# A change to a kernel

A Trainium2 kernel in raw Bass. Each change is traced through the code before it is run; then its result is given, and at the end why.

## The inputs

The reference program's inputs, by name, type and shape:

~~~text
x: float32 [1250, 768]
src: int32 [20000]
dst: int32 [20000]
edge_type_8: int32 [20000]
edge_weight: float32 [20000]
L0_gnn_W1: float32 [768, 2048]
L0_gnn_att_src1: float32 [4, 512]
L0_gnn_att_dst1: float32 [4, 512]
L0_gnn_b1: float32 [2048]
L0_gnn_W2: float32 [2048, 768]
L0_gnn_att_src2: float32 [1, 768]
L0_gnn_att_dst2: float32 [1, 768]
L0_gnn_b2: float32 [768]
L1_gnn_W1: float32 [8, 768, 768]
L1_gnn_root1: float32 [768, 768]
L1_gnn_b1: float32 [768]
L1_gnn_W2: float32 [8, 768, 768]
L1_gnn_root2: float32 [768, 768]
L1_gnn_b2: float32 [768]
L2_gnn_Wd: float32 [768, 24]
L2_gnn_bd: float32 [24]
L2_gnn_Wu: float32 [24, 768]
L2_gnn_bu: float32 [768]
L2_gnn_W1: float32 [768, 256]
L2_gnn_b1: float32 [256]
L2_gnn_W2: float32 [256, 768]
L2_gnn_b2: float32 [768]
L3_gnn_W: float32 [64, 64]
L3_gnn_attn_l: float32 [1, 12, 64]
L3_gnn_attn_r: float32 [1, 12, 64]
L3_gnn_W_res: float32 [64, 64]
~~~

## The kernel

This version passes the check below. Parts that the changes do not touch are left out, as marked.

~~~python
from contextlib import ExitStack
import concourse.bass as bass
from concourse import mybir
F32 = mybir.dt.float32
F32R = mybir.dt.float32r
BF16 = mybir.dt.bfloat16
F16 = mybir.dt.float16
I32 = mybir.dt.int32
ALU = mybir.AluOpType
ACT = mybir.ActivationFunctionType
AX_X = mybir.AxisListType.X
P = 125
NEVER = 30000.0
class Chain:
    def __init__(self, eng, done):
        self.eng, self.done, self.base, self.k = eng, done, 0, 0
    def mark(self, ins):
        ins.then_inc(self.done, 1)
        self.k += 1
    def wait(self):
        self.eng.wait_ge(self.done, self.base + self.k)
    def __call__(self, ins):
        self.mark(ins)
        self.wait()
    def loop(self, i, per):
        self.before = self.base + self.k
        self.base, self.k = self.before + i * per, 0
    def end(self, trips, per):
        assert self.k == per, f"{self.k} signals an iteration, not {per}"
        self.base, self.k = self.before + trips * per, 0
def build(nc, a, out):
    N, D = a["x"].shape
    E, = a["src"].shape
    NT = N // P
    KD = D // 128
    HD = D // 2
    GT = 5
    ET = -(-E // 128)
    EP = ET + GT
    NG = -(-ET // GT)
    R = a["L1_gnn_W1"].shape[0]
    FULL = E // 128
    TAIL = E - FULL * 128
    ROWS1 = ET - 128
    assert TAIL and GT * NG <= EP
    U = 4
    WIN = 32
    NW = 4 * NT
    CT = 4 * WIN
    NB = 64 + NT
    FC = R + 4
    MOST = NW * -(-ET // U)
# ... lines 53 to 55 left out
    BOT = a["L2_gnn_Wd"].shape[1]
    G2 = a["L2_gnn_W1"].shape[1]
    KG2 = G2 // 128
    PRE = 4
    V3 = (H0 + 1) * NT
    PAIR = 2 * NT
    SLOPE = 0.2
    ABSENT = 1e30
    CEILING = 1e29
    TINY = 1e-16
    EPS = 1e-5
    PARTS = [(0, 4), (4, 4), (8, NT - 8)]
    with ExitStack() as ctx:
        def sb(name, shape, dt=F32):
            return ctx.enter_context(nc.sbuf_tensor(name, shape, dt))
        def sem(name):
            return ctx.enter_context(nc.semaphore(name))
        def dram(name, shape, dt=F32):
            return nc.dram_tensor(name, shape, dt).ap()
        bank = [ctx.enter_context(nc.psum_tensor(f"bank{i}", [128, 512], F32)) for i in range(8)]
# ... lines 76 to 84 left out
        WIN_RUN, WIN_SHIFT, TILE_RUN, TILE_SHIFT = 0, NW, 2 * NW, 2 * NW + 12
        edge = sb("edge", [128, 6, EP])
        DST, SRC, TYP, EW, REL_W, TMP = range(6)
# ... lines 88 to 99 left out
        REST = 26300
        XW = -(-KD * N // 16) * 16
        def placed(name, at, *shape, dt=F32R):
            n = 1
            for k in shape:
                n *= k
            assert at % 16 == 0
            with nc.sbuf_tensor(name + "_before", [128, at], F32), nc.sbuf_tensor(name, [128, n], dt) as t:
                v = t[:, :]
            names = "abcd"[:len(shape)]
            return v.rearrange(f"p ({' '.join(names)}) -> p {' '.join(names)}", **dict(zip(names, shape)))
# ... lines 111 to 113 left out
        HW = KD * HD
# ... lines 115 to 117 left out
        arena = sb("arena", [128, fixed + REST])
# ... lines 119 to 134 left out
        rest = fixed
        mask = cut(rest, NT, N, parts=P)
        at = rest + NT * N
        raw = cut(at, 4, 2, 128, dt=I32)
# ... lines 139 to 199 left out
        bias_row = cut(w_at + 6 * HW + 4 * HD, D, parts=P)
        assert w_at + 6 * HW + 4 * HD + D <= rest + REST
        wd = cut(rest, KD, BOT)
        wu = cut(rest + 256, D, parts=BOT)
        bd_col = cut(rest + 256 + D, 1, parts=BOT)
        bu_row = cut(rest + 260 + D, D, parts=P)
        tT = cut(rest + 260 + 2 * D, N, parts=BOT)
        gw1 = cut(rest + 260 + 2 * D + N, KD, G2)
        gb1_row = cut(rest + 260 + 2 * D + N + KD * G2, G2, parts=P)
        gcn_at = rest + 260 + 2 * D + N + KD * G2 + G2
        assert gcn_at <= w_at and GT * (D + 128) <= 6 * HW
        gw2 = cut(rest, KG2, D)
        zT = cut(rest + KG2 * D, KG2, N)
        gb2_row = cut(rest + KG2 * D + KG2 * N, D, parts=P)
        wadj = cut(w_at, NT, NT, CT, parts=P)
        agg1 = cut(gcn_at, NT, G2, parts=P)
        assert gcn_at + NT * G2 <= w_at
        assert NT * NT * CT <= 6 * HW
        at = w_at + 6 * HW
        xs = cut(at, NT, G2, parts=P)
        assert at + NT * G2 <= rest + REST, at + NT * G2 - rest
        agg2 = cut(2 * node, NT, G2, parts=P)
        mask_d = dram("mask_d", [N, N])
        inv_d = dram("inv_d", [N * R, 1])
        y_d = dram("y_d", [R * N, D])
        wadj_d = dram("wadj_d", [NT, P, NT * CT])
        dinv_d = dram("dinv_d", [N, 1])
        consts = sem("consts")
        phase_end, gate = sem("phase_end"), sem("gate")
        loaded = sem("loaded")
        dve_step = sem("dve_step")
        rows_ready, diag_ready, spans_spread = sem("rows_ready"), sem("diag_ready"), sem("spans_spread")
        reach_ready, table_made, table_ready = sem("reach_ready"), sem("table_made"), sem("table_ready")
        edges_turned, edges_taken = sem("edges_turned"), sem("edges_taken")
        hot_ready = [sem(f"hot_ready{i}") for i in range(U)]
        hot_used = [sem(f"hot_used{i}") for i in range(U)]
        window_counted, count_taken, weight_taken = sem("window_counted"), sem("count_taken"), sem("weight_taken")
        tile_turned, tile_taken = sem("tile_turned"), sem("tile_taken")
        wadj_stored, wadj_loaded = [sem(f"wadj_stored{i}") for i in range(2)], sem("wadj_loaded")
        inv_ready, inv_stored = sem("inv_ready"), sem("inv_stored")
        dinv_ready, dinv_stored, dinv_loaded = sem("dinv_ready"), sem("dinv_stored"), sem("dinv_loaded")
        pool_step, w_landed = sem("pool_step"), sem("w_landed")
        piece_made, piece_taken = sem("piece_made"), sem("piece_taken")
        score_masked, weight_made = sem("score_masked"), sem("weight_made")
        score_turned, turned_taken = sem("score_turned"), sem("turned_taken")
        agg_made, agg_taken = sem("agg_made"), sem("agg_taken")
        elu_in, elu_exp, hidden_ready = sem("elu_in"), sem("elu_exp"), sem("hidden_ready")
        hidden_turned, hT_ready, part_made, part_taken = sem("hidden_turned"), sem("hT_ready"), sem("part_made"), sem("part_taken")
        h_made, h_ready = sem("h_made"), sem("h_ready")
        diag_made, s_spread, s_row_ready = sem("diag_made"), sem("s_spread"), sem("s_row_ready")
        w3_cleared, w3_loaded, w3_turned, w3T_ready = sem("w3_cleared"), sem("w3_loaded"), sem("w3_turned"), sem("w3T_ready")
        iota_ready, bias_loaded = sem("iota_ready"), sem("bias_loaded")
        far_marked, ln_taken, own_shifted, own_ready = sem("far_marked"), sem("ln_taken"), sem("own_shifted"), sem("own_ready")
        acc_cleared, ln_shifted, own_counted, ln_out = sem("acc_cleared"), sem("ln_shifted"), sem("own_counted"), sem("ln_out")
        mask_stored, mask_loaded = sem("mask_stored"), sem("mask_loaded")
        f_made, f_taken, r_taken = sem("f_made"), sem("f_taken"), sem("r_taken")
        t_made, t_taken = sem("t_made"), sem("t_taken")
        w_in_loaded, w_out_loaded = sem("w_in_loaded"), sem("w_out_loaded")
        att_loaded, b1_loaded = sem("att_loaded"), sem("b1_loaded")
        x_loaded = [sem(f"x_loaded{i}") for i in range(2)]
        x_used = sem("x_used")
        bulk_loaded = sem("bulk_loaded")
        raw_loaded = [sem(f"raw_loaded{i}") for i in range(2)]
        w_ready, prod_made, prod_taken = sem("w_ready"), sem("prod_made"), sem("prod_taken")
        piece_high = sem("piece_high")
        y_stored = [sem(f"y_stored{i}") for i in range(4)]
        pick_ready = [sem(f"pick_ready{i}") for i in range(GT)]
        row_landed = [sem(f"row_landed{i}") for i in range(GT)]
        slot_used = [sem(f"slot_used{i}") for i in range(GT)]
        sum_made, sum_taken = sem("sum_made"), sem("sum_taken")
        mm_made, mm_taken = sem("mm_made"), sem("mm_taken")
        sqrt_in, sqrt_done = sem("sqrt_in"), sem("sqrt_done")
        stored = [sem(f"stored{i}") for i in range(2)]
        ln_done = sem("ln_done")
        def spread(v, n):
            return v.partition_broadcast(n)
        def settle(eng):
            eng.sem_inc(gate, 1)
        phases = {}
        def next_phase(eng):
            n = phases[eng] = phases.get(eng, 0) + 1
            eng.drain().then_inc(phase_end, 1)
            eng.wait_ge(phase_end, 5 * n)
        def arrive(eng):
            phases[eng] = phases.get(eng, 0) + 1
            eng.drain().then_inc(phase_end, 1)
        def unit(u):
            return u + 1 + PRE
        def piece(u, c):
            return 3 * u + c + 1 + 3 * PRE
        counts = {}
        def tick(name, by=1):
            counts[name] = counts.get(name, 0) + by
            return counts[name]
        PIECES = [(k, c) for k in range(KD) for c in range(3)]
        def pe_turn(pe, name, src, kd):
            for k in range(kd):
                for c, (t0, nt) in enumerate(PARTS):
                    q = tick(name) - 1
                    if q >= 6:
                        pe.wait_ge(piece_taken, q - 5)
                    for t in range(nt):
                        ins = pe.transpose(bank[q % 6][:, t * P:(t + 1) * P], src[:, t0 + t, k * 128:(k + 1) * 128], ident[0:P, 0:P])
                    ins.then_inc(piece_made, 1)
        def act_turn(act, name, dst, kd, done=None):
            for k in range(kd):
                for c, (t0, nt) in enumerate(PARTS):
                    q = tick(name) - 1
                    act.wait_ge(piece_made, q + 1)
                    act.copy(dst[:, k, t0 * P:(t0 + nt) * P], bank[q % 6][:, 0:nt * P]).then_inc(done or piece_taken, 1)
        def dve_turn_low(dve, c):
            for q in range(3 * KD):
                k, (t0, nt) = q // 3, PARTS[q % 3]
                v = slice(t0 * P, (t0 + nt) * P)
                dve.wait_ge(piece_high, 3 * KD * c + q + 1)
                b = (3 * KD * (c + 1) + q) % 6
                dve.tensor_tensor(xT_lo[:, k, v], bank[b][:, 0:nt * P], xT_hi[:, k, v].bitcast(F32), op=ALU.subtract).then_inc(piece_taken, 1)
        def dve_stats(dve, chain, t, d):
            for h in range(2):
                chain.mark(dve.bn_stats(stats[:, d, h], t[:, d, h * HD:(h + 1) * HD]))
        def dve_norm(dve, chain, t, to):
            chain.wait()
            for d in range(NT):
                chain.mark(dve.bn_aggr(moments[:, d], stats[:, d].rearrange("p a b -> p (a b)")))
            chain.wait()
            dve.tensor_scalar(rstd[:], moments[:, :, 1], EPS, None, op0=ALU.add).then_inc(sqrt_in, 1)
            dve.wait_ge(sqrt_done, tick("sqrt_dve"))
            chain(dve.reciprocal(rstd[:], rstd[:]))
            for d in range(NT):
                dve.tensor_scalar(to[:, d], t[:, d], moments[:, d, 0:1], rstd[:, d:d + 1], op0=ALU.subtract, op1=ALU.mult).then_inc(ln_done, 1)
        def act_sqrt(act, name, v):
            act.wait_ge(sqrt_in, tick(name))
            act.activation(v, v, ACT.Sqrt).then_inc(sqrt_done, 1)
# ... lines 333 to 366 left out
        def dve_units(dve, chain, uh, sc, srow, leave, late, part, before=None):
            dve.wait_ge(s_row_ready, uh + 1)
            for s in range(-1, NT + 3):
                if s + 1 < NT:
                    d = s + 1
                    if before:
                        before(d)
                    dve_unit_mask(dve, chain, uh * NT + d, 2, d, sc[:, d % 2], mask[:, d], srow, s_row_low, al_d[:, d:d + 1])
                if 0 <= s - 2 < NT:
                    leave(uh * NT + (s - 2), s - 2)
# ... lines 377 to 380 left out
        def act_unit_exp(act, u, d, sc):
            act.wait_ge(score_masked, unit(u))
            act.activation(sc, sc, ACT.Exp, scale=-1.0, bias=low[:, d % 4:d % 4 + 1], accum_out=den[:, d % 4:d % 4 + 1]).then_inc(weight_made, 1)
        def dve_unit_mask(dve, chain, u, lag, d, sc, mask_row, srow, srow_low, ald, between=None):
            dve.wait_ge(score_turned, piece(u - lag, 2))
            chain.mark(dve.scalar_tensor_tensor(sc, srow, ald, srow_low, op0=ALU.add, op1=ALU.min))
            then = between() if between else None
            chain.wait()
            settle(dve)
            if then:
                then()
            dve.tensor_tensor_reduce(out=sc, in0=sc, in1=mask_row, scale=1.0, scalar=CEILING,
                                     op0=ALU.add, op1=ALU.min, accum_out=low[:, d % 4:d % 4 + 1]).then_inc(score_masked, 1)
        def pe_unit_turn(pe, u, sc):
            pe.wait_ge(weight_made, unit(u))
            for c, (t0, nt) in enumerate(PARTS):
                pe.wait_ge(turned_taken, piece(u - 1, c))
                for t in range(nt):
                    ins = pe.transpose(bank[c][0:P, t * P:(t + 1) * P], sc[:, (t0 + t) * P:(t0 + t + 1) * P], ident[0:P, 0:P])
                ins.then_inc(score_turned, 1)
        def act_unit_take(act, u, tsc):
            act.wait_ge(agg_made, unit(u - 2))
            for c, (t0, nt) in enumerate(PARTS):
                act.wait_ge(score_turned, piece(u, c))
                act.copy(tsc[:, t0:t0 + nt], bank[c][0:P, 0:nt * P].rearrange("p (t n) -> p t n", n=P)).then_inc(turned_taken, 1)
        def pe_unit_sum(pe, u, tsc, banks, feats):
            pe.wait_ge(agg_taken, unit(u - 2))
            for c, (t0, nt) in enumerate(PARTS):
                pe.wait_ge(turned_taken, piece(u, c))
                for t in range(t0, t0 + nt):
                    for b, f in zip(banks, feats(t)):
                        w = f.shape[-1]
                        ins = pe.matmul(bank[b][0:P, 0:w], tsc[:, t], f, start=(t == 0), stop=(t == NT - 1))
            ins.then_inc(agg_made, 1)
        def dve_unit_rden(dve, chain, u, d):
            dve.wait_ge(agg_made, unit(u))
            q = slice(d % 4, d % 4 + 1)
            chain(dve.tensor_scalar(rden[:, q], den[:, q], TINY, None, op0=ALU.add))
            chain(dve.reciprocal(rden[:, q], rden[:, q]))
            return rden[:, q]
        def dve_diag(dve, v, ring, sd, als):
            dve.wait_ge(s_spread, unit(v - ring))
            dve.tensor_scalar(sd, ident[0:P, 0:P], als, -1.0, op0=ALU.mult, op1=ALU.mult).then_inc(diag_made, 1)
        def pe_spread(pe, v, t, b0, sd):
            pe.wait_ge(diag_made, v + 1)
            pe.matmul(bank[b0 + t // 4][0:P, (t % 4) * P:(t % 4 + 1) * P], ones[0:P, 0:P], sd, start=True, stop=True).then_inc(s_spread, 1)
        def act_spread(act, v, c, b0, srow, low):
            t0, nt = PARTS[c]
            act.wait_ge(s_spread, unit(v + (t0 + nt - 1)))
            w = slice(t0 * P, (t0 + nt) * P)
            act.copy(srow[:, w], bank[b0 + c][0:P, 0:nt * P])
            return act.activation(low[:, w], bank[b0 + c][0:P, 0:nt * P], ACT.Copy, scale=SLOPE)
        def dve_s_row(dve, uh, sd):
            for t in range(NT):
                dve_diag(dve, uh * NT + t, 2, sd[:, t % 2], al_s[:, t:t + 1])
        def pe_s_row(pe, uh, sd):
            pe.wait_ge(turned_taken, piece(uh * NT - 1, 2))
            for t in range(NT):
                pe_spread(pe, uh * NT + t, t, 0, sd[:, t % 2])
        def act_s_row(act, uh, srow):
            for c in range(3):
                ins = act_spread(act, uh * NT, c, 0, srow, s_row_low)
            ins.then_inc(s_row_ready, 1)
        def entries(engine, at, n, low, high, why=None):
            return nc.values_load_multi_w_load_instructions(table[0:1, at:at + n], engines=[engine], min_val=low, max_val=high,
                                                            skip_runtime_bounds_check_because=why)[1]
        def tile_runs(engine):
            return [0, *entries(engine, TILE_RUN, NT, 1, NT * NG)]
        def window_runs(engine, d):
            return entries(engine, WIN_RUN + 4 * d, 4, 1, MOST), entries(engine, WIN_SHIFT + 4 * d, 4, -MOST * U, ET, "the tile it leads to is checked in the loop")
        def sum_pool(pool, p, src_d, width):
            runs = tile_runs(mybir.EngineType.Pool)
            past = runs[NT] * p if p else 0
            for d in range(NT):
                with pool.Fori(runs[d], runs[d + 1]) as j:
                    for k in range(GT):
                        pool.wait_ge(pick_ready[k], j + past + 1)
                        settle(pool)
                        pool.indirect_dma_start(gathered[:, k, 0:width], None, src_d,
                                                bass.IndirectOffsetOnAxis(ap=idx_slot[:, k:k + 1], axis=0)).then_inc(row_landed[k], 16)
# ... lines 461 to 468 left out
                    tile = nc.s_assert_within(j * GT + shift, 0, ET - 1)
                    for k in range(GT):
                        t = tile + k
                        dve.wait_ge(slot_used[k], j + past + 1)
                        dve.tensor_copy(idx_slot[:, k:k + 1], idx[:, bass.ds(t, 1)])
                        dve.tensor_scalar(pick[:, k], iota_row[:, d * P:(d + 1) * P], edge[:, DST, bass.ds(t, 1)],
                                          edge[:, weight, bass.ds(t, 1)], op0=ALU.is_equal, op1=ALU.mult).then_inc(pick_ready[k], 1)
                if d:
                    dve.wait_ge(sum_made, p * NT + d)
                    take(d - 1).then_inc(sum_taken, 1)
            dve.wait_ge(sum_made, (p + 1) * NT)
            take(NT - 1).then_inc(sum_taken, 1)
        def sum_pe(pe, p, width):
            halves = [(h * HD, HD) for h in range(2)] if width == D else [(0, width)]
            runs = tile_runs(mybir.EngineType.PE)
            past = runs[NT] * p if p else 0
            pe.wait_ge(iota_ready, 1)
            for d in range(NT):
                first, end = runs[d], runs[d + 1]
                acc = bank[2 * (d % 2):2 * (d % 2) + 2]
                q = tick("sum_pe")
                if q > 2:
                    pe.wait_ge(sum_taken, q - 2)
                for (o, w), b in zip(halves, acc):
                    pe.matmul(b[0:P, 0:w], zeros[0:1, 0:P], zeros[0:1, 0:w], start=True, stop=False)
                with pe.Fori(first, end) as j:
                    for k in range(GT):
                        pe.wait_ge(pick_ready[k], j + past + 1)
                        pe.wait_ge(row_landed[k], (j + past + 1) * 16)
                        for (o, w), b in zip(halves, acc):
                            ins = pe.matmul(b[0:P, 0:w], pick[:, k], gathered[:, k, o:o + w], start=False, stop=False)
                        ins.then_inc(slot_used[k], 1)
                for (o, w), b in zip(halves, acc):
                    ins = pe.matmul(b[0:P, 0:w], zeros[0:1, 0:P], zeros[0:1, 0:w], start=False, stop=True)
                ins.then_inc(sum_made, 1)
        block = ctx.enter_context(nc.Block())
        @block.sync
        def _(sp):
            for s in y_stored:
                sp.sem_inc(s, 16)
            sp.dma_start(node_a, a["x"].rearrange("(n p) d -> p n d", p=P)).then_inc(bulk_loaded, 16)
            sp.wait_ge(rows_ready, 1)
            for i, v in enumerate([a["dst"], a["src"], a["edge_type_8"], a["edge_weight"]]):
                to = raw[:, i] if i < 3 else rows[:, i]
                sp.dma_start(to[0:128, 0, :], v[0:128 * 128].rearrange("(t e) -> t e", e=128)).then_inc(loaded, 16)
                sp.dma_start(to[0:FULL - 128, 1, :], v[128 * 128:FULL * 128].rearrange("(t e) -> t e", e=128)).then_inc(loaded, 16)
                sp.dma_start(to[FULL - 128:FULL - 127, 1, 0:TAIL], v[FULL * 128:E].rearrange("(t e) -> t e", e=TAIL)).then_inc(loaded, 16)
            sp.dma_start(w_in, a["L0_gnn_W1"].rearrange("(k p) c -> p k c", p=128)[:, :, 0:C0]).then_inc(w_in_loaded, 16)
            sp.dma_start(att_rows[:, 0], spread(a["L0_gnn_att_src1"][0, :], P)).then_inc(att_loaded, 16)
            sp.dma_start(att_rows[:, 1], spread(a["L0_gnn_att_dst1"][0, :], P)).then_inc(att_loaded, 16)
            sp.dma_start(b1_row, spread(a["L0_gnn_b1"][0:C0], P)).then_inc(b1_loaded, 16)
            for d in range(NT):
                sp.wait_ge(weight_taken, 12 * (d + 1))
                sp.dma_start(wadj_d[d], wt[:, d % 2].rearrange("p s c -> p (s c)")).then_inc(wadj_stored[d % 2], 16)
                if d:
                    sp.wait_ge(ln_taken, d)
                    sp.dma_start(mask_d[(d - 1) * P:d * P, :], mask[:, d - 1]).then_inc(mask_stored, 16)
            sp.wait_ge(ln_taken, NT)
            sp.dma_start(mask_d[(NT - 1) * P:NT * P, :], mask[:, NT - 1]).then_inc(mask_stored, 16)
            sp.wait_ge(inv_ready, 1)
            for i in range(4):
                w = min(WIN, P - WIN * i)
                sp.dma_start(inv_d.rearrange("(d n r) o -> n d (r o)", n=P, r=R)[WIN * i:WIN * i + w],
                             inv_count[0:w].rearrange("p (d i) r -> p d i r", i=4)[:, :, i]).then_inc(inv_stored, 16)
            for i in range(2):
                sp.wait_ge(wadj_stored[i], 16 * NT // 2)
            sp.dma_start(w_out, a["L0_gnn_W2"][0:C0, :].rearrange("(k p) c -> p k c", p=128)).then_inc(w_out_loaded, 16)
            next_phase(sp)
            sp.wait_ge(dinv_ready, 1)
            for i in range(4):
                w = min(WIN, P - WIN * i)
                sp.dma_start(dinv_d.rearrange("(d n) o -> n d o", n=P)[WIN * i:WIN * i + w],
                             dinv_win[0:w].rearrange("p (d i o) -> p d i o", i=4, o=1)[:, :, i], allow_slow_non_contiguous=True).then_inc(dinv_stored, 16)
            sp.wait_ge(dinv_stored, 16 * 4)
            sp.dma_start(dinv[:].rearrange("p (d o) -> p d o", o=1), dinv_d.rearrange("(d n) o -> n d o", n=P),
                         allow_slow_non_contiguous=True).then_inc(dinv_loaded, 16)
            with sp.Fori(1, H0) as h:
                sp.wait_ge(h_made, unit(h * NT - 1))
                sp.dma_start(w_in, a["L0_gnn_W1"].rearrange("(k p) c -> p k c", p=128)[:, :, bass.ds(h * C0, C0)]).then_inc(w_in_loaded, 16)
                sp.wait_ge(agg_taken, unit(h * NT - 1))
                sp.dma_start(att_rows[:, 0], spread(a["L0_gnn_att_src1"][bass.ds(h, 1), :].rearrange("o c -> (o c)"), P)).then_inc(att_loaded, 16)
                sp.dma_start(att_rows[:, 1], spread(a["L0_gnn_att_dst1"][bass.ds(h, 1), :].rearrange("o c -> (o c)"), P)).then_inc(att_loaded, 16)
                sp.dma_start(b1_row, spread(a["L0_gnn_b1"][bass.ds(h * C0, C0)], P)).then_inc(b1_loaded, 16)
                sp.wait_ge(part_made, unit(h * NT - 1))
                sp.dma_start(w_out, a["L0_gnn_W2"][bass.ds(h * C0, C0), :].rearrange("(k p) c -> p k c", p=128)).then_inc(w_out_loaded, 16)
            next_phase(sp)
            sp.dma_start(wide_rows[:, 0], spread(a["L0_gnn_att_src2"][0, :], P)).then_inc(att_loaded, 16)
            sp.dma_start(wide_rows[:, 1], spread(a["L0_gnn_att_dst2"][0, :], P)).then_inc(att_loaded, 16)
            sp.dma_start(b2_row, spread(a["L0_gnn_b2"], P)).then_inc(b1_loaded, 16)
            for d in range(NT):
                if d >= 2:
                    sp.wait_ge(x_used, d - 1)
                sp.dma_start(x_slot[:, d % 2], a["x"][d * P:(d + 1) * P, :]).then_inc(x_loaded[d % 2], 16)
            next_phase(sp)
            for c in range(2):
                with sp.Fori(0, R) as r:
                    for h in range(2):
                        for n in range(NT):
                            i = (h * NT + n) % 4
                            sp.wait_ge(prod_taken, unit(r * (2 * NT) + ((c * (R + 1) + 1) * 2 + h) * NT + n))
                            sp.dma_start(y_d[bass.ds(r * N + n * P, P), h * HD:(h + 1) * HD], y_stage[:, i]).then_inc(y_stored[i], 16)
                next_phase(sp)
            for v, t in ((wd, a["L2_gnn_Wd"].rearrange("(k p) c -> p k c", p=128)), (wu, a["L2_gnn_Wu"]),
                         (bd_col, a["L2_gnn_bd"].rearrange("(p o) -> p o", o=1)), (bu_row, spread(a["L2_gnn_bu"], P)),
                         (gw1, a["L2_gnn_W1"].rearrange("(k p) c -> p k c", p=128)), (gb1_row, spread(a["L2_gnn_b1"], P))):
                sp.dma_start(v, t).then_inc(bulk_loaded, 16)
            sp.dma_start(wadj.rearrange("p d s c -> p d (s c)"), wadj_d.rearrange("d p c -> p d c")).then_inc(wadj_loaded, 16)
            next_phase(sp)
            sp.dma_start(gw2, a["L2_gnn_W2"].rearrange("(k p) c -> p k c", p=128)).then_inc(bulk_loaded, 16)
            sp.dma_start(gb2_row, spread(a["L2_gnn_b2"], P)).then_inc(bulk_loaded, 16)
            sp.dma_start(att3[:, 0], spread(a["L3_gnn_attn_l"][0].rearrange("h c -> (h c)"), P)).then_inc(w3_loaded, 16)
            sp.dma_start(att3[:, 1], spread(a["L3_gnn_attn_r"][0].rearrange("h c -> (h c)"), P)).then_inc(w3_loaded, 16)
            sp.wait_ge(w3_cleared, 1)
            for i, w in enumerate((a["L3_gnn_W"], a["L3_gnn_W_res"])):
                for q in range(2):
                    sp.dma_start(w3[q * C3:(q + 1) * C3, i, q * C3:(q + 1) * C3], w).then_inc(w3_loaded, 16)
            next_phase(sp)
            sp.dma_start(mask, mask_d.rearrange("(n p) s -> p n s", p=P)).then_inc(mask_loaded, 16)
            next_phase(sp)
            for d in range(NT):
                sp.wait_ge(ln_done, 3 * NT + d + 1)
                sp.dma_start(out[d * P:(d + 1) * P, :], node_b[:, d]).then_inc(stored[d % 2], 16)
            for i in range(2):
                sp.wait_ge(stored[i], 16 * NT // 2)
        @block.gpsimd
        def _(pool):
            pool.memset(ident[:], 0.0).then_inc(consts, 1)
            pool.memset(ones[:], 1.0).then_inc(consts, 1)
            pool.memset(zeros[:], 0.0).then_inc(consts, 1)
            pool.memset(minus_one[:], -1.0).then_inc(consts, 1)
            pool.memset(far[:], ABSENT).then_inc(consts, 1)
            pool.memset(tri, 0.0).then_inc(consts, 1)
            pool.memset(bounds[:, 0], NEVER).then_inc(consts, 1)
            pool.memset(bounds[:, 1], 0.0).then_inc(consts, 1)
            pool.iota(starts.rearrange("p (d i) -> p d i", i=4), pattern=[[P, NT + 1], [WIN, 4]], base=0, channel_multiplier=0,
                      allow_small_or_imprecise_dtypes=True).then_inc(consts, 1)
            pool.wait_ge(consts, 9)
            pool.tensor_copy(bounds[:, 0, 0:NW], starts[:, 0:NW]).then_inc(consts, 1)
            pool.tensor_copy(bounds[:, 1, 0:NW], starts[:, 1:NW + 1]).then_inc(consts, 1)
            for i in range(2):
                pool.iota(bounds[:, i, 64:NB], pattern=[[P, NT]], base=i * P, channel_multiplier=0,
                          allow_small_or_imprecise_dtypes=True).then_inc(consts, 1)
            pool.affine_select(out=ident[:], in_=ident[:], compare_op=ALU.not_equal, fill=1.0, base=0,
                               pattern=[[-1, 128]], channel_multiplier=1).then_inc(consts, 1)
            pool.affine_select(out=tri[:, 0:NW], in_=tri[:, 0:NW], compare_op=ALU.is_ge, fill=1.0, base=-1,
                               pattern=[[-1, NW]], channel_multiplier=1).then_inc(consts, 1)
            pool.affine_select(out=tri[:, NW:], in_=tri[:, NW:], compare_op=ALU.is_ge, fill=1.0, base=-65,
                               pattern=[[-1, NT]], channel_multiplier=1).then_inc(consts, 1)
            pool.wait_ge(consts, 16)
            pool.affine_select(out=tri[:, NW:], in_=tri[:, NW:], compare_op=ALU.is_ge, fill=0.0, base=-64,
                               pattern=[[0, NT]], channel_multiplier=1).then_inc(consts, 1)
            pool.iota(iota_row[:], pattern=[[1, N + 4]], base=0, channel_multiplier=0, allow_small_or_imprecise_dtypes=True).then_inc(consts, 1)
            pool.wait_ge(tile_taken, 1)
            pool.memset(node_a, 0.0).then_inc(acc_cleared, 1)
            next_phase(pool)
            pool.wait_ge(inv_stored, 16 * 4)
            with pool.Fori(0, NG) as g:
                pool.tensor_copy(idx_slot[:], idx_cnt[:, bass.ds(g * GT, GT)]).then_inc(pool_step, 1)
                pool.wait_ge(pool_step, g * 2 + 1)
                settle(pool)
                for k in range(GT):
                    pool.indirect_dma_start(w_slot[:, k:k + 1], None, inv_d,
                                            bass.IndirectOffsetOnAxis(ap=idx_slot[:, k:k + 1], axis=0)).then_inc(w_landed, 16)
                pool.wait_ge(w_landed, (g + 1) * 16 * GT)
                pool.tensor_copy(edge[:, REL_W, bass.ds(g * GT, GT)], w_slot[:]).then_inc(pool_step, 1)
                pool.wait_ge(pool_step, g * 2 + 2)
            next_phase(pool)
            next_phase(pool)
            pool.iota(iota_row[:], pattern=[[1, N + 4]], base=0, channel_multiplier=0, allow_small_or_imprecise_dtypes=True).then_inc(iota_ready, 1)
            for c in range(2):
                W, root, b = (a[f"L1_gnn_{n}{c + 1}"] for n in ("W", "root", "b"))
                pool.dma_start(bias_row, spread(b, P)).then_inc(bias_loaded, 16)
                for h in range(2):
                    if c:
                        pool.wait_ge(w_ready, unit(2 * (R + 1) * c + h - 2))
                    pool.dma_start(w_raw[:, h], root.rearrange("(k p) c -> p k c", p=128)[:, :, h * HD:(h + 1) * HD]).then_inc(raw_loaded[h], 16)
                with pool.Fori(0, R) as r:
                    for h in range(2):
                        pool.wait_ge(w_ready, unit(r * 2 + ((c * (R + 1) + 1) * 2 + h - 2)))
                        pool.dma_start(w_raw[:, h], W[bass.ds(r, 1), :, h * HD:(h + 1) * HD].rearrange("o (k p) c -> p (o k) c", p=128)).then_inc(raw_loaded[h], 16)
                for i in range(4):
                    pool.wait_ge(y_stored[i], 16 * (R * 2 * NT // 4 * (c + 1) + 1))
                sum_pool(pool, c, y_d, D)
                next_phase(pool)
            next_phase(pool)
            pool.memset(w3, 0.0).then_inc(w3_cleared, 1)
            next_phase(pool)
            next_phase(pool)
        @block.scalar
        def _(act):
            for s in (prod_taken, weight_made, hT_ready):
                act.sem_inc(s, PRE)
            act.sem_inc(turned_taken, 3 * PRE)
            act_turn(act, "turn_act", xT, KD)
            def act_logs(d):
                act.wait_ge(tile_taken, 3 * (d + 1))
                if d:
                    act.wait_ge(ln_taken, d)
                act.activation(ln_row, mask[:, d], ACT.Relu, bias=minus_one[0:P, 0:1]).then_inc(ln_shifted, 1)
                act.wait_ge(ln_shifted, d + 1)
                act.activation(ln_row, ln_row, ACT.Ln, bias=ones[0:P, 0:1]).then_inc(ln_out, 1)
                act.wait_ge(own_counted, d + 1)
                act.activation(mask[:, d], mask[:, d], ACT.Relu, scale=-ABSENT, bias=far[0:P, 0:1]).then_inc(far_marked, 1)
                act.activation(own_ln[:, d % 2], own_far[:, d % 2], ACT.Relu, bias=minus_one[0:P, 0:1]).then_inc(own_shifted, 1)
                act.wait_ge(own_shifted, d + 1)
                act.activation(own_ln[:, d % 2], own_ln[:, d % 2], ACT.Ln, bias=ones[0:P, 0:1])
                act.activation(own_far[:, d % 2], own_far[:, d % 2], ACT.Relu, scale=-ABSENT, bias=far[0:P, 0:1]).then_inc(ln_out, 1)
            for w in range(NW + 3):
                d, i = w // 4, w % 4
# ... lines 678 to 684 left out
                if w >= 4 and i < 3:
                    t0, nt = PARTS[i]
                    act.wait_ge(tile_turned, 3 * (d - 1) + i + 1)
                    act.copy(mask[:, d - 1, t0 * P:(t0 + nt) * P], bank[6][0:P, 0:nt * P]).then_inc(tile_taken, 1)
                    if i == 2:
                        act_logs(d - 1)
# ... lines 691 to 749 left out
            def act_3(u, k):
                if k + 2 >= 0:
                    act_unit_exp(act, u + (k + 2), k + 2, score3[:, (k + 2) % 4])
                if k + 1 >= 0:
                    act_unit_take(act, u + (k + 1), turned3[:, (k + 1) % 2])
            def act_pair(i, last):
                for k in range(PAIR):
                    u = i * PAIR + V3
                    if k + 2 < PAIR or not last:
                        act_3(u, k)
                    elif k + 1 < PAIR:
                        act_unit_take(act, u + (k + 1), turned3[:, (k + 1) % 2])
                    q, d = k // NT + 1, k % NT
                    if 3 <= d < 6 and (q == 1 or not last):
                        ins = act_spread(act, u + q * NT, d - 3, 5, s_row3[:, q % 2], s_low3[:, q % 2])
                        if d == 5:
                            ins.then_inc(s_row_ready, 1)
# ... lines 767 to 863 left out
                def half_product(m, p, h):
                    pe.wait_ge(w_ready, unit(m))
                    for n in range(NT):
                        pe.wait_ge(prod_taken, unit(p + (n - 4)))
                        b, v = bank[(h * NT + n) % 4][0:P, 0:HD], slice(n * P, (n + 1) * P)
                        for k in range(KD):
                            pe.matmul(b, xT_hi[:, k, v], w_hi[:, h, k], start=(k == 0), stop=False)
                            pe.matmul(b, xT_hi[:, k, v], w_lo[:, h, k], start=False, stop=False)
                            ins = pe.matmul(b, xT_lo[:, k, v], w_hi[:, h, k], start=False, stop=(k == KD - 1))
                        ins.then_inc(prod_made, 1)
# ... lines 874 to 953 left out
            def pe_pair(i, last):
                for k in range(PAIR):
                    u, q, d = i * PAIR + V3, k // NT, k % NT
                    if k + 1 < PAIR or not last:
                        pe_unit_turn(pe, u + (k + 1), score3[:, (k + 1) % 4])
                    h = i * 2 + q
                    pe_unit_sum(pe, u + k, turned3[:, k % 2], [3 + k % 2], lambda t: [node_a[:, t, bass.ds(h * C3, C3)]])
                    if d < NT // 2 and (q == 0 or not last):
                        if d == 0:
                            pe.wait_ge(s_row_ready, h + (H0 + 2))
                        for t in (2 * d, 2 * d + 1):
                            pe_spread(pe, u + ((q + 1) * NT + t), t, 5, s_diag3[:, ((q + 1) * NT + t) % 4])
# ... lines 966 to 969 left out
        def _(dve):
# ... lines 971 to 988 left out
            chain(dve.scalar_tensor_tensor(dst_low, rows[:, 0], NEVER, rows[:, 0], op0=ALU.is_lt, op1=ALU.mult))
            chain(dve.tensor_reduce(span[:, 2:4], dst_low, axis=AX_X, op=ALU.max))
            for i in range(4):
                ins = dve.tensor_scalar(diags[:, i], ident[:], span[:, i:i + 1], None, op0=ALU.mult)
            ins.then_inc(diag_ready, 1)
            dve.wait_ge(spans_spread, 1)
            chain(dve.tensor_copy(limits[0:NB], bank[6][0:NB, 0:2]))
            chain.mark(dve.tensor_scalar(touch[:, 0], bank[7][0:NB, 0:ET], limits[0:NB, 1:2], None, op0=ALU.is_lt))
            chain(dve.tensor_scalar(touch[:, 1], bank[7][0:NB, 256:256 + ET], limits[0:NB, 0:1], None, op0=ALU.is_ge))
            chain(dve.tensor_tensor(touch[:, 2], touch[:, 0], touch[:, 1], op=ALU.mult))
            chain.mark(dve.scalar_tensor_tensor(touch[:, 0], iota_row[0:NB, 0:ET], 1.0, touch[:, 2], op0=ALU.add, op1=ALU.mult))
            chain(dve.tensor_scalar(touch[:, 3], iota_row[0:NB, 0:ET], -1.0, float(ET), op0=ALU.mult, op1=ALU.add))
            chain.mark(dve.tensor_tensor(touch[:, 1], touch[:, 3], touch[:, 2], op=ALU.mult))
            chain(dve.tensor_reduce(reach[:, 0:1], touch[:, 0], axis=AX_X, op=ALU.max))
            chain(dve.tensor_reduce(reach[:, 1:2], touch[:, 1], axis=AX_X, op=ALU.max))
            chain(dve.tensor_scalar(reach[:, 5:6], reach[:, 1:2], 1.0, -1.0, op0=ALU.max, op1=ALU.mult))
            chain(dve.tensor_scalar(reach[:, 2:3], reach[:, 5:6], float(ET), None, op0=ALU.add))
            chain(dve.tensor_tensor(reach[:, 3:4], reach[:, 0:1], reach[:, 2:3], op=ALU.subtract))
            chain(dve.tensor_scalar(reach[:, 6:7], reach[:, 3:4], 1.0, None, op0=ALU.max))
            chain(dve.tensor_scalar(touch[:, 3, 0:ET], iota_row[0:NB, 0:ET], group[0:NB], reach[:, 6:7], op0=ALU.mult, op1=ALU.is_lt))
            dve.tensor_reduce(reach[:, 4:5], touch[:, 3, 0:ET], axis=AX_X, op=ALU.add).then_inc(reach_ready, 1)
            dve.wait_ge(table_made, 1)
            run_row, first_row, shift_row = diags[0:1, 0, 0:NW + NT], diags[0:1, 1, 0:NB], diags[0:1, 2, 0:NB]
            chain.mark(dve.tensor_copy(run_row, bank[6][0:1, 16:16 + NW + NT]))
            chain(dve.tensor_copy(first_row, bank[6][0:1, 80:80 + NB]))
            chain.mark(dve.tensor_copy(table[:, WIN_RUN:WIN_RUN + NW], run_row[:, 0:NW]))
            chain.mark(dve.tensor_copy(table[:, TILE_RUN:TILE_RUN + NT], run_row[:, NW:]))
            chain.mark(dve.tensor_copy(shift_row, first_row))
            chain.wait()
            chain.mark(dve.scalar_tensor_tensor(shift_row[:, 1:NW], run_row[:, 0:NW - 1], -float(U), first_row[:, 1:NW], op0=ALU.mult, op1=ALU.add))
            chain(dve.scalar_tensor_tensor(shift_row[:, 65:NB], run_row[:, NW:NW + NT - 1], -float(GT), first_row[:, 65:NB], op0=ALU.mult, op1=ALU.add))
            chain(dve.tensor_copy(table[:, WIN_SHIFT:WIN_SHIFT + NW], shift_row[:, 0:NW]))
            dve.tensor_copy(table[:, TILE_SHIFT:TILE_SHIFT + NT], shift_row[:, 64:NB]).then_inc(table_ready, 1)
            dve.wait_ge(edges_turned, 1)
            for i in range(4):
                chain.mark(dve.tensor_copy(edge[:, i, 0:ET], bank[i][:, 0:ET]))
            chain.wait()
            chain(dve.scalar_tensor_tensor(edge[:, TMP], edge[:, TYP], float(N), edge[:, SRC], op0=ALU.mult, op1=ALU.add))
            chain(dve.tensor_copy(idx_y[:], edge[:, TMP]))
            chain(dve.tensor_scalar(edge[:, TMP], edge[:, DST], float(N - 1), float(R), op0=ALU.min, op1=ALU.mult))
            chain(dve.tensor_tensor(edge[:, TMP], edge[:, TMP], edge[:, TYP], op=ALU.add))
            chain.mark(dve.tensor_copy(idx_cnt[:], edge[:, TMP]))
            chain(dve.tensor_copy(feat[:, :, R + 1], edge[:, EW]))
            chain(dve.tensor_tensor(edge[:, TMP], edge[:, EW], feat[:, :, R + 1], op=ALU.subtract))
            chain(dve.tensor_copy(feat[:, :, R + 2], edge[:, TMP]))
            chain(dve.tensor_tensor(edge[:, TMP], edge[:, TMP], feat[:, :, R + 2], op=ALU.subtract))
            chain.mark(dve.tensor_copy(feat[:, :, R + 3], edge[:, TMP]))
            for r in range(R):
                chain.mark(dve.tensor_scalar(feat[:, :, r], edge[:, TYP], float(r), None, op0=ALU.is_equal))
            chain.wait()
            dve.drain().then_inc(edges_taken, 1)
            dve.wait_ge(table_ready, 1)
            def count_own(d):
                dve.wait_ge(tile_taken, 3 * (d + 1))
                if d >= 1:
                    finish_own(d - 1)
                dve.tensor_tensor(own_far[:, d % 2], mask[:, d, d * P:(d + 1) * P], ident[0:P, 0:P], op=ALU.add).then_inc(own_counted, 1)
            def finish_own(d):
                dve.wait_ge(mask_stored, 16 * (d + 1))
                dve.wait_ge(ln_out, 2 * (d + 1))
                dve.tensor_tensor(mask[:, d, d * P:(d + 1) * P], own_far[:, d % 2], own_ln[:, d % 2], op=ALU.subtract).then_inc(own_ready, 1)
            def take_log(d):
                dve.wait_ge(far_marked, d + 1)
                dve.tensor_tensor(mask[:, d], mask[:, d], ln_row, op=ALU.subtract).then_inc(ln_taken, 1)
            def weight_sum(w):
                d, i = w // 4, w % 4
                dve.wait_ge(window_counted, w + 1)
                if d >= 2 and i == 0:
                    dve.wait_ge(wadj_stored[d % 2], 16 * (d // 2))
                for c, (t0, nt) in enumerate(PARTS):
                    dve.wait_ge(count_taken, 3 * w + c + 1)
                    dve.tensor_reduce(wt[:, d % 2, t0:t0 + nt, WIN * i:WIN * (i + 1)],
                                      bank[3 * (w % 2) + c][0:P, 0:nt * CT].rearrange("p (t q c) -> p t c q", t=nt, q=4)[:, :, :, 1:4],
                                      axis=AX_X, op=ALU.add).then_inc(weight_taken, 1)
            for w in range(NW):
                d, i = w // 4, w % 4
                if i == 0:
                    first = end if w else 0
                    ends, shifts = window_runs(mybir.EngineType.DVE, d)
                else:
                    first = end
                end, shift = ends[i], shifts[i]
                if d >= 1 and i == 3:
                    count_own(d - 1)
                if d >= 2 and i == 1:
                    take_log(d - 2)
                at = d * P + WIN * i
                with dve.Fori(first, end) as j:
                    tile = nc.s_assert_within(j * U + shift, 0, ET - 1)
                    for k in range(U):
                        t = tile + k
                        dve.wait_ge(hot_used[k], j + 1)
                        dve.scalar_tensor_tensor(combos[:, k], iota_row[:, at:at + WIN].unsqueeze(1).to_broadcast([128, 4, WIN]), edge[:, DST, bass.ds(t, 1)],
                                                 feat[:, bass.ds(t, 1), R:FC].rearrange("p o c -> p (o c)").unsqueeze(2).to_broadcast([128, 4, WIN]),
                                                 op0=ALU.is_equal, op1=ALU.mult)
                        dve.tensor_scalar(hot_src[:, k], iota_half, edge[:, SRC, bass.ds(t, 1)], None, op0=ALU.is_equal).then_inc(hot_ready[k], 1)
                if w:
                    weight_sum(w - 1)
            weight_sum(NW - 1)
            own = bank[7][0:WIN, 0:NW * FC].rearrange("p (w f) -> p w f", f=FC)
            chain(dve.tensor_scalar(inv_count[:], own[:, :, 0:R], 1.0, None, op0=ALU.max))
            dve.reciprocal(inv_count[:], inv_count[:]).then_inc(inv_ready, 1)
            chain(dve.tensor_reduce(dinv_win[:], own[:, :, R + 1:FC], axis=AX_X, op=ALU.add))
            chain(dve.tensor_scalar(dinv_win[:], dinv_win[:], 1.0, None, op0=ALU.add))
            take_log(NT - 2)
            count_own(NT - 1)
            take_log(NT - 1)
            finish_own(NT - 1)
            dve.drain().then_inc(sqrt_in, 1)
            dve.wait_ge(sqrt_done, tick("sqrt_dve"))
            dve.reciprocal(dinv_win[:], dinv_win[:]).then_inc(dinv_ready, 1)
            next_phase(dve)
            A_STEPS = 7 * NT + 1
            with dve.Fori(0, H0) as h:
                chain.loop(h, A_STEPS)
                dve.wait_ge(att_loaded, (h + 1) * 32)
                dve.wait_ge(b1_loaded, (h + 1) * 16)
                for n in range(NT):
                    dve.wait_ge(h_ready, h * NT + (n + 1))
                    for i, al in enumerate((al_s, al_d)):
                        chain(dve.tensor_tensor_reduce(out=hidden[:, i], in0=h_head[:, n], in1=att_rows[:, i], scale=1.0, scalar=0.0,
                                                       op0=ALU.mult, op1=ALU.add, accum_out=al[:, n:n + 1]))
                chain(dve.tensor_scalar(al_d[:], al_d[:], SLOPE - 1.0, None, op0=ALU.mult))
                dve_s_row(dve, h, s_diag)
                def leave_a(u, d):
                    r = dve_unit_rden(dve, chain, u, d)
                    dve.wait_ge(hidden_turned, unit(u - 2))
                    b = bank[3 + d % 2][0:P, 0:C0]
                    chain(dve.scalar_tensor_tensor(hidden[:, d % 2], b, r, b1_row, op0=ALU.mult, op1=ALU.add))
                    dve.tensor_scalar(b, hidden[:, d % 2], 0.0, None, op0=ALU.min).then_inc(elu_in, 1)
                def elu_a(u, d):
                    dve.wait_ge(elu_exp, u + 1)
                    chain(dve.scalar_tensor_tensor(hidden[:, d % 2], bank[3 + d % 2][0:P, 0:C0], -1.0, hidden[:, d % 2], op0=ALU.add, op1=ALU.max))
                    settle(dve)
                    dve.drain().then_inc(hidden_ready, 1)
                    dve.drain().then_inc(agg_taken, 1)
                def part_a(u, d):
                    dve.wait_ge(part_made, unit(u))
                    for g in range(2):
                        v = node_a[:, d, g * HD:(g + 1) * HD]
                        ins = dve.tensor_tensor(v, v, bank[6 + g][0:P, 0:HD], op=ALU.add)
                    ins.then_inc(part_taken, 1)
                dve.wait_ge(acc_cleared, 1)
                dve_units(dve, chain, h, score, s_row, leave_a, elu_a, part_a)
                chain.end(H0, A_STEPS)
            next_phase(dve)
            dve.wait_ge(att_loaded, (H0 + 1) * 32)
            dve.wait_ge(b1_loaded, (H0 + 1) * 16)
            def wide_logit(n, i, al):
                return dve.tensor_tensor_reduce(out=logit_out[:, n % 2], in0=node_a[:, n], in1=wide_rows[:, i], scale=1.0, scalar=0.0,
                                                op0=ALU.mult, op1=ALU.add, accum_out=al[:, n:n + 1])
            def before_b(n):
                chain(wide_logit(n, 1, al_d))
                chain(dve.tensor_scalar(al_d[:, n:n + 1], al_d[:, n:n + 1], SLOPE - 1.0, None, op0=ALU.mult))
            for n in range(NT):
                if n >= 2:
                    chain.wait()
                chain.mark(wide_logit(n, 0, al_s))
            chain.wait()
            dve_s_row(dve, H0, s_diag)
            def leave_b(u, d):
                r = dve_unit_rden(dve, chain, u, d)
                for g in range(2):
                    v = slice(g * HD, (g + 1) * HD)
                    chain.mark(dve.scalar_tensor_tensor(node_b[:, d, v], bank[3 + 2 * (d % 2) + g][0:P, 0:HD], r, b2_row[:, v], op0=ALU.mult, op1=ALU.add))
                chain.wait()
                settle(dve)
                dve.drain().then_inc(agg_taken, 1)
                dve.wait_ge(x_loaded[d % 2], 16 * (d // 2 + 1))
                dve.tensor_tensor(node_b[:, d], node_b[:, d], x_slot[:, d % 2], op=ALU.add).then_inc(x_used, 1)
                dve.wait_ge(x_used, d + 1)
                dve_stats(dve, chain, node_b, d)
# ... lines 1161 to 1165 left out
                def split(m, i, h):
                    dve.wait_ge(raw_loaded[h], (i + 1) * 16)
                    dve.wait_ge(prod_made, unit(m * NT + (-NT - 1)))
                    chain(dve.tensor_copy(w_hi[:, h], w_raw[:, h]))
                    dve.tensor_tensor(w_lo[:, h], w_raw[:, h], w_hi[:, h].bitcast(F32), op=ALU.subtract).then_inc(w_ready, 1)
# ... lines 1171 to 1194 left out
                def take(d):
                    for g in range(2):
                        v = to[:, d, g * HD:(g + 1) * HD]
                        ins = dve.tensor_tensor(v, v, bank[2 * (d % 2) + g][0:P, 0:HD], op=ALU.add)
                    return ins
# ... lines 1200 to 1254 left out
            next_phase(dve)
            dve.wait_ge(mask_loaded, 16)
            chain(dve.tensor_scalar(al3[:, 1], al3[:, 1], SLOPE - 1.0, None, op0=ALU.mult))
            def diag_3(v, k, h, t):
                dve_diag(dve, v, 4, s_diag3[:, k % 4], al3[:, 0, t, bass.ds(h, 1)])
            def mask_3(v, m, h, between=None):
                d = m % NT
                if d == 0:
                    dve.wait_ge(s_row_ready, h + (H0 + 2))
                q = (m // NT) % 2
                dve_unit_mask(dve, chain, v, 4, m, score3[:, m % 4], mask[:, d], s_row3[:, q], s_low3[:, q],
                              al3[:, 1, d, bass.ds(h, 1)], between)
            def rden_3(v, k):
                dve.wait_ge(weight_made, unit(v))
                r = rden[:, k % 4:k % 4 + 1]
                chain.mark(dve.tensor_scalar(r, den[:, k % 4:k % 4 + 1], TINY, None, op0=ALU.max))
                return lambda: chain.mark(dve.reciprocal(r, r))
# ... lines 1272 to 1279 left out
                    def between():
                        then = rden_3(u + (k + 1), k + 1) if k + 1 < PAIR or not last else None
                        if d < NT // 2 and (q == 0 or not last):
                            for t in (2 * d, 2 * d + 1):
                                n = (q + 1) * NT + t
                                diag_3(u + n, n, i * 2 + (q + 1), t)
                        return then
# ... lines 1287 to 1309 left out
_INS = ['x', 'src', 'dst', 'edge_type_8', 'edge_weight', 'L0_gnn_W1', 'L0_gnn_att_src1', 'L0_gnn_att_dst1', 'L0_gnn_b1',
# ... lines 1311 to 1313 left out
def kernel(**inputs):
# ... lines 1315 to 1320 left out
    for name in _INS:
        v = _np.ascontiguousarray(inputs[name])
        arrays[f"in_{name}_dram"] = v
        args[name] = nc.dram_tensor(f"in_{name}_dram", v.shape, _mybir.dt.from_np(v.dtype), kind="ExternalInput").ap()
    out = nc.dram_tensor("out_0_dram", inputs["x"].shape, _mybir.dt.float32, kind="ExternalOutput").ap()
# ... lines 1326 to 1329 left out
~~~

## The check

Each version is built for the chip and then run in the instruction-level simulator with its race detector on. The run must end, and the outputs must be finite and agree with the reference within bounds. A version can fail by a data race, a semaphore race, a deadlock, NaN or inf, wrong values, a read of memory that it has not written, or a refusal by the build. The simulator fills memory that was never written with NaN and refuses most reads of bytes that still belong to an earlier tile.

## Change 1, to the kernel above

~~~diff
--- before.py
+++ after.py
@@ -251,7 +251,7 @@
         iota_ready, bias_loaded = sem("iota_ready"), sem("bias_loaded")
         far_marked, ln_taken, own_shifted, own_ready = sem("far_marked"), sem("ln_taken"), sem("own_shifted"), sem("own_ready")
         acc_cleared, ln_shifted, own_counted, ln_out = sem("acc_cleared"), sem("ln_shifted"), sem("own_counted"), sem("ln_out")
-        mask_stored, mask_loaded = sem("mask_stored"), sem("mask_loaded")
+        mask_stored, mask_loaded = [sem(f"mask_stored{i}") for i in range(2)], sem("mask_loaded")
         f_made, f_taken, r_taken = sem("f_made"), sem("f_taken"), sem("r_taken")
         t_made, t_taken = sem("t_made"), sem("t_taken")
         w_in_loaded, w_out_loaded = sem("w_in_loaded"), sem("w_out_loaded")
@@ -520,11 +520,6 @@
             for d in range(NT):
                 sp.wait_ge(weight_taken, 12 * (d + 1))
                 sp.dma_start(wadj_d[d], wt[:, d % 2].rearrange("p s c -> p (s c)")).then_inc(wadj_stored[d % 2], 16)
-                if d:
-                    sp.wait_ge(ln_taken, d)
-                    sp.dma_start(mask_d[(d - 1) * P:d * P, :], mask[:, d - 1]).then_inc(mask_stored, 16)
-            sp.wait_ge(ln_taken, NT)
-            sp.dma_start(mask_d[(NT - 1) * P:NT * P, :], mask[:, NT - 1]).then_inc(mask_stored, 16)
             sp.wait_ge(inv_ready, 1)
             for i in range(4):
                 w = min(WIN, P - WIN * i)
@@ -620,6 +615,9 @@
             pool.iota(iota_row[:], pattern=[[1, N + 4]], base=0, channel_multiplier=0, allow_small_or_imprecise_dtypes=True).then_inc(consts, 1)
             pool.wait_ge(tile_taken, 1)
             pool.memset(node_a, 0.0).then_inc(acc_cleared, 1)
+            for d in range(NT):
+                pool.wait_ge(ln_taken, d + 1)
+                pool.dma_start(mask_d[d * P:(d + 1) * P, :], mask[:, d]).then_inc(mask_stored[d % 2], 16)
             next_phase(pool)
             pool.wait_ge(inv_stored, 16 * 4)
             with pool.Fori(0, NG) as g:
@@ -1040,11 +1038,9 @@
             dve.wait_ge(table_ready, 1)
             def count_own(d):
                 dve.wait_ge(tile_taken, 3 * (d + 1))
-                if d >= 1:
-                    finish_own(d - 1)
                 dve.tensor_tensor(own_far[:, d % 2], mask[:, d, d * P:(d + 1) * P], ident[0:P, 0:P], op=ALU.add).then_inc(own_counted, 1)
             def finish_own(d):
-                dve.wait_ge(mask_stored, 16 * (d + 1))
+                dve.wait_ge(mask_stored[d % 2], 16 * (d // 2 + 1))
                 dve.wait_ge(ln_out, 2 * (d + 1))
                 dve.tensor_tensor(mask[:, d, d * P:(d + 1) * P], own_far[:, d % 2], own_ln[:, d % 2], op=ALU.subtract).then_inc(own_ready, 1)
             def take_log(d):
@@ -1069,6 +1065,8 @@
                     first = end
                 end, shift = ends[i], shifts[i]
                 if d >= 1 and i == 3:
+                    if d >= 3:
+                        finish_own(d - 3)
                     count_own(d - 1)
                 if d >= 2 and i == 1:
                     take_log(d - 2)
@@ -1091,8 +1089,10 @@
             chain(dve.tensor_reduce(dinv_win[:], own[:, :, R + 1:FC], axis=AX_X, op=ALU.add))
             chain(dve.tensor_scalar(dinv_win[:], dinv_win[:], 1.0, None, op0=ALU.add))
             take_log(NT - 2)
+            finish_own(NT - 3)
             count_own(NT - 1)
             take_log(NT - 1)
+            finish_own(NT - 2)
             finish_own(NT - 1)
             dve.drain().then_inc(sqrt_in, 1)
             dve.wait_ge(sqrt_done, tick("sqrt_dve"))
~~~

### Trace

1. The hunks, in order.
 - Semaphores: `mask_stored` turns from one semaphore into a list of two.
 - SP: the stores of `mask[:, d]` into `mask_d` are removed, with their waits on `ln_taken`.
 - Pool: after the `node_a` memset, a loop over `d` waits `ln_taken` ≥ d+1 and stores `mask[:, d]`, adding 16 to `mask_stored[d % 2]`.
 - DVE `count_own`: the call `finish_own(d - 1)` is removed.
 - DVE `finish_own`: it waits `mask_stored[d % 2]` ≥ 16*(d//2+1).
 - DVE window loop: at i == 3 with d ≥ 3, `finish_own(d - 3)` comes before `count_own(d - 1)`.
 - DVE tail: `finish_own(NT - 3)` and `finish_own(NT - 2)` are added.

2. Is every tile finished exactly once? Write NT = n. NT is even, since other lines wait `16 * NT // 2` on both halves. The loop has d = 3 .. n-1, so it finishes 0 .. n-4. The tail finishes n-3, n-2, n-1. That gives n calls in ascending order, so `own_ready` still totals n. All NT diagonal blocks are written.

3. Do the semaphore values fit? Stores 0, 2, 4 go to `mask_stored[0]` and 1, 3, 5 to `mask_stored[1]`. Finish of 0 waits 16 on the first, of 1 waits 16 on the second, of 2 waits 32 on the first, of 5 waits 48 on the second. The last, n-1, waits 16*n/2 on the second, which receives n/2 stores. All values are reachable, and each is the exact total through that store.

4. Can two stores in flight fill one count together? The Trainium skill's DMA page warns that a semaphore shared by transfers in flight can reach its value before the earlier one has landed.
 - Store d+2 shares the semaphore of store d. Pool issues it after `ln_taken` ≥ d+3, signalled by `take_log(d+2)`.
 - In the loop `take_log(d+2)` runs at tile d+4, i == 1, while `finish_own(d)` runs at tile d+3, i == 3. For d = 0: finish at tile 3, i == 3, and `take_log(2)` at tile 4, i == 1.
 - At the end: `take_log(n-2)` follows the loop, whose last tile ran `finish_own(n-4)`. `take_log(n-1)` follows `finish_own(n-3)` in the tail.
 - So DVE passes the wait for store d before Pool can issue store d+2, and the increments of the two are ordered with that wait. Stores d and d+1 may overlap, on different semaphores.

5. Does the later finish overwrite a live half of `own_far` or `own_ln`? Both are indexed `d % 2`.
 - `count_own(d-1)` writes half (d-1)%2, which equals (d-3)%2. `finish_own(d-3)`, the previous owner's last reader, is placed directly before it. For d = 3, finish 0 reads half 0, then count 2 writes half 0.
 - Counts 0 and 1 have no earlier owner. In the tail finish n-3 precedes count n-1, the same half; at the last tile finish n-4 precedes count n-2.
 - The read and the following write are both DVE instructions in queue order. The Vector page says the next op does not start until the pipe has emptied; its stale-data warning concerns a read after a write, while this pair is a write after a read.
 - ACT's reads and its in-place Relu of that half are covered by `ln_out` ≥ 2*(d+1) in `finish_own`. For tile 0 the value 2 arrives with the Relu of `own_far`, the last ACT access.
 - ACT rewrites `own_ln` for tile d-1 only after `own_counted` ≥ d, signalled by `count_own(d-1)`, which sits behind `finish_own(d-3)` in the strict FIFO. Closed for both buffers.

6. Can the stored row be altered while Pool's DMA reads it? `take_log(d)` completes the row and signals `ln_taken` d+1; Pool stores after that. The next printed writer of `mask[:, d]` is `finish_own(d)`, which waits for the full 16 of that store. ACT's accesses to the row precede `far_marked` d+1, which `take_log(d)` awaits. As before, `mask_d` receives the row without the own-block change, and SBUF receives the change afterwards.

7. Does a ring of waits appear?
 - ACT: `act_logs(d)` needs `ln_taken` ≥ d and `own_counted` ≥ d+1. DVE at tile 3, i == 3 needs store 0 (from `take_log(0)` at tile 2, i == 1) and `ln_out` ≥ 2 (from `act_logs(0)`). Then `count_own(2)` releases ACT inside `act_logs(2)`.
 - Middle, tile 6: finish 3 needs `take_log(3)` at tile 5, i == 1, already passed.
 - Tail: `take_log(n-2)` needs `far_marked` n-1; `count_own(n-2)` at tile n-1 released it. Finish n-3 needs `take_log(n-3)`, done at tile n-1, i == 1. `count_own(n-1)` then lets `act_logs(n-1)` pass `own_counted`, and `take_log(n-1)` follows. Finishes n-2 and n-1 need only Pool's last two stores.
 - Pool in that loop waits only on `ln_taken`. Its earlier wait, `tile_taken` ≥ 1, comes from ACT's first copy, and `acc_cleared` is signalled before the loop. No cycle is found.

8. Is SP harmed by losing its waits? It now runs `weight_taken` 12*(d+1), then the `wadj_d` store. Reuse of `wt[:, d % 2]` is held by `wadj_stored[d % 2]` ≥ 16*(d//2) in `weight_sum`. Thus store d+2 still cannot be issued before DVE has seen store d. The removed `ln_taken` waits guarded only the moved stores, since `inv_count` and `w_out` have their own waits or are not tied to mask rows; the exact place of `w_out` is in left-out lines.

9. Is Pool's DMA legal and complete before use? It is a plain float32 SBUF-to-DRAM copy with 125 partitions outermost, no cast. Pool already issues plain `dma_start` directly after a `wait_ge`, as for `w_raw`. DVE observes every store through `finish_own` before its `next_phase`, so the later load of `mask` from `mask_d` is several barriers behind. A Vector two-port operation may delay Pool's descriptors, which costs time only. One semaphore is added to roughly 120.

10. Weighing: the riskiest new access is the reuse of `own_far[:, d % 2]` with the finish delayed by one tile. It is closed by `finish_own(d - 3)` standing before `count_own(d - 1)`, with the tail order matching. Paired stores are closed by the two semaphores and the `take_log` order. No failing schedule follows from the printed lines, so the forecast is a pass, with a small remainder for the left-out ACT lines.

Verdict before the run: it passes the check (chance of passing: 90 in 100).

### Result

The version failed with a data race.

~~~text
RaceCondition: Single-core race (core 0)
WRITE(arena) without proper synchronization with prior op READ(arena) which is DVE instruction #383, but this WRITE is only synchronized with DVE instructions through #379.
Prior Instruction I-17247 : DVE TensorTensor wait:S[ln_out]>=2 out=[dt.float32@arena_set+22860:[[49160, 125], [1, 125]]] in=[dt.float32@arena_set+47004:[[49160, 125], [1, 125]], dt.float32@arena_set+47254:[[49160, 125], [1, 125]]] op=AluOpType.subtract  update:S[own_ready]++1
Current Instruction I-17249 : DVE TensorTensor wait:S[tile_taken]>=9 out=[dt.float32@arena_set+47004:[[49160, 125], [1, 125]]] in=[dt.float32@arena_set+25610:[[49160, 125], [1, 125]], dt.float32@ident_set:[[128, 125], [1, 125]]] op=AluOpType.add  update:S[own_counted]++1
~~~

## Trying a fix

The message reports a write after a read. Prior I-17247, DVE instruction #383, is `finish_own(0)`: it waits `ln_out` ≥ 2 and reads `own_far` half 0 at +47004. Current I-17249 is `count_own(2)`: it waits `tile_taken` ≥ 9 and writes +47004, synchronized only through #379. Step 5 wrongly accepted DVE queue order as enough. Moving `finish_own(0)` from before `count_own(1)` to directly before `count_own(2)` set this off: before, `finish_own(0)` ran before `count_own(1)`, and `finish_own(1)`'s `ln_out` wait, reached through `own_counted`, proved it complete before `count_own(2)` wrote. The repair can supply a completion wait. Tile d-2 used the half last, and its finish makes `own_ready` d-1. A wait inside `count_own` covers the loop and the tail's `count_own(NT - 1)`, and protects ACT's `own_ln` reuse through `own_counted`.

~~~diff
--- before.py
+++ after.py
@@ -1039,4 +1039,6 @@
             def count_own(d):
                 dve.wait_ge(tile_taken, 3 * (d + 1))
+                if d >= 2:
+                    dve.wait_ge(own_ready, d - 1)
                 dve.tensor_tensor(own_far[:, d % 2], mask[:, d, d * P:(d + 1) * P], ident[0:P, 0:P], op=ALU.add).then_inc(own_counted, 1)
             def finish_own(d):
~~~

Before `count_own(d)`, finishes 0 through d-2 have been issued, so `own_ready` reaches exactly d-1; the next increment comes after the wait. Thus each half is read before it is rewritten, with no new cycle, since those finishes stand earlier in the same queue. The remaining risk is SP's early `w_out` load: it lost `ln_taken` ≥ NT, and its place is left out. If it likely shares bytes with `ln_row`, a second race would show. Chance of passing: 80 in 100.

The patched version passed the check.

The run confirms that the `own_ready` wait closes the reported pair; the patched version was not run on a chip. It cures the fault with a real completion wait and keeps the whole change, giving up only back-to-back issue of the finish and the next count. The race feared on `w_out`, a guess at left-out lines, did not show. The wait could instead stand before the calls of `count_own` in the window loop and the tail.

## Why change 1 failed

The rule comes from the message: for this checker, DVE queue order does not order a write after an earlier read; a wait must reach the reader, or an explicit drain must stand between the two. Formerly `count_own(1)` signalled `own_counted` after `finish_own(0)`, and the `ln_out` wait of `finish_own(1)` brought that signal back through ACT. The removal alone did not set the race off: the change also puts `finish_own(0)` after that signal, directly before `count_own(2)`, and the only wait between the two, `tile_taken` ≥ 9, does not cover the read.

Chip harm is unsettled. The Trainium skill's VectorE page measures stale read-after-write without a semaphore, and says an instruction that is not held starts earlier. Two in-order passes over the same elements are likely harmless.

The trace in hindsight. Step 5 reached the exact pair and closed it on "DVE instructions in queue order". It took the page's statement that the next op does not start until the pipe is empty as a fence. The same passage calls that a start-to-start gap, and adds that an instruction not held starts earlier. Limiting the warning to read-after-write left the write-after-read without any line that closes it. Its end, "Closed for both buffers", holds for `own_ln`, which ACT rewrites only behind `own_counted`, and is false for `own_far`.

The printed code pointed to the need. `Chain` lets an engine wait on its own earlier instructions, and the `wide_logit` loop runs `chain.wait()` from n = 2 before `logit_out[:, n % 2]` is written again; that pair is a write after a write, also on one engine. Following the old chain would have shown that `count_own(1)` now signals before `finish_own(0)` reads, so that even a kept wait for `ln_out` ≥ 4 would not cover the read.

Step 10 rested its pass on the same adjacency, so it falls too. The counts of steps 2 and 3, the store order of step 4 and the conclusion of step 7 stand on recount. One sentence of step 7 is false: finishes n-2 and n-1 need not only Pool's last two stores but also `ln_out` ≥ 2*(n-1) and 2*n. ACT reaches both counts on signals that DVE has already issued, `own_counted` n among them, so no ring follows.

To carry over. When the last read of a reused slot is moved on one engine, list which signals are still sent after it and which waits bring them back before the slot is rewritten. For a reused slot, look for a semaphore wait that covers the last reader even if reader and writer share the engine, since this checker did not accept DVE queue order.
